# A change to a kernel

A Trainium2 kernel in raw Bass. Each change is traced through the code before it is run; then its result is given, and at the end why.

## The inputs

The reference program's inputs, by name, type and shape:

~~~text
x: float32 [4, 512, 256]
ctx_768: float32 [4, 64, 192]
g_xattn: float32 [2]
g_ffn: float32 [2]
L0_xattn_Wq: float32 [256, 256]
L0_xattn_bq: float32 [256]
L0_xattn_Wk: float32 [192, 256]
L0_xattn_bk: float32 [256]
L0_xattn_Wv: float32 [192, 256]
L0_xattn_bv: float32 [256]
L0_xattn_Wo: float32 [256, 256]
L0_xattn_bo: float32 [256]
L0_ffn_Wg: float32 [8, 256]
L0_ffn_bg: float32 [8]
L0_ffn_w1: float32 [8, 512, 256]
L0_ffn_w2: float32 [8, 256, 256]
L1_xattn_w_q: float32 [256, 1024]
L1_xattn_w_k: float32 [192, 1024]
L1_xattn_w_v: float32 [192, 1024]
L1_xattn_w_out: float32 [1024, 256]
L1_xattn_b_out: float32 [256]
L1_ffn_Win: float32 [256, 64]
L1_ffn_bin_: float32 [64]
L1_ffn_W1: float32 [64, 16]
L1_ffn_b1: float32 [64, 16]
L1_ffn_W2: float32 [64, 16]
L1_ffn_b2: float32 [64]
L1_ffn_Wout: float32 [64, 256]
L1_ffn_bout: float32 [256]
~~~

## The kernel

This version passes the check below. Parts that the changes do not touch are left out, as marked.

~~~python
from contextlib import ExitStack
import numpy as np
import concourse.bass as bass
from concourse import mybir
ALU = mybir.AluOpType
ACT = mybir.ActivationFunctionType
AX = mybir.AxisListType
F32 = mybir.dt.float32
F32R = mybir.dt.float32r
I32 = mybir.dt.int32
U32 = mybir.dt.uint32
ds = bass.ds
P = 128
B, S, C = 4, 512, 256
KV, CK = 64, 192
KP = CK // 2
NTOK = B * S
TILES = NTOK // P
TPB = S // P
KC = C // P
H = 16
PAIRS = H // 2
D0 = C // H
D1 = 64
HK = H * KV
CLAMP = 10000.0
EPS = 1e-5
NE, TOPK = 8, 2
# ... lines 29 to 32 left out
VW = D0 + 1
# ... lines 34 to 55 left out
def gated_blocks(nc, x, ctxt, wq0, wk0, wv0, wo0, wg, w1, w2, wqt1, wk1, wv1, wo1, fwin, fwout, rows, out):
    top = ExitStack()
    with top:
        def sbuf(name, shape, dt=F32):
            return top.enter_context(nc.sbuf_tensor(name, shape, dt))
        xres = sbuf("xres", [P, TILES, C])
# ... lines 62 to 68 left out
        def c(name):
            return cst[:, COL[name][0]:COL[name][1]]
        with ExitStack() as ffn:
            w1l = ffn.enter_context(nc.sbuf_tensor("ffn0_w1_lo", [P, NE * KC, 2 * FF], F32R))
            w2l = ffn.enter_context(nc.sbuf_tensor("ffn0_w2_lo", [P, NE * 2, C], F32R))
            w_in = ffn.enter_context(nc.semaphore("ffn0_w_in"))
# ... lines 75 to 80 left out
def attention0(nc, c, x, ctxt, wq0, wk0, wv0, wo0, rows, xres, xn_dram, cst, gates, mhalf, wg, w1, w2, w1l, w2l, w_in, lg):
    with ExitStack() as keep:
        def sbuf(name, shape, dt=F32, on=keep):
            return on.enter_context(nc.sbuf_tensor(f"a0_{name}", shape, dt))
        bkh, bkl = (sbuf(f"blockk_{s}", [P, B, KC, 8 * KV], F32R) for s in ("hi", "lo"))
        bvh, bvl = (sbuf(f"blockv_{s}", [P, B * PAIRS, 2 * VW], F32R) for s in ("hi", "lo"))
# ... lines 87 to 89 left out
        wghl = sbuf("wg_hi_lo", [P, KC, 2 * NE], F32R)
        mean, rstd = sbuf("ln_mean_var", [P, TILES, 2]), sbuf("ln_rstd", [P, TILES])
# ... lines 92 to 94 left out
def prepare0(nc, c, x, ctxt, wq0, wk0, wv0, wo0, rows, xres, cst, gates, mhalf,
             bkh, bkl, bvh, bvl, wqh, wql, woh, wol, bos, wg, wghl, mean, rstd, w1, w2, w1l, w2l, w_in):
    with ExitStack() as ctx:
        def sbuf(name, shape, dt=F32):
            return ctx.enter_context(nc.sbuf_tensor(f"kv0_{name}", shape, dt))
        def sem(name):
            return ctx.enter_context(nc.semaphore(f"kv0_{name}"))
# ... lines 102 to 106 left out
        kf, vf = sbuf("k_full", [P, KC, B * KV]), sbuf("v_full", [P, B, C])
        kh, kl = sbuf("k_hi", [P, KC, B * KV]), sbuf("k_lo", [P, KC, B * KV])
        wgr = sbuf("wg_raw", [P, KC, NE])
        st, ve = sbuf("ln_stats", [P, TILES, 6]), sbuf("ln_var_eps", [P, TILES])
        psk = ctx.enter_context(nc.psum_tensor("kv0_psk", [P, KC, 512], F32))
        psv = ctx.enter_context(nc.psum_tensor("kv0_psv", [P, 2, 512], F32))
        cst_in, ctx_in, wk_in, wv_in, wq_in, wo_in = (sem(n) for n in (
            "cst_in", "ctx_in", "wk_in", "wv_in", "wq_in", "wo_in"))
        x_in = [sem(f"x_in{b}") for b in range(B)]
# ... lines 116 to 122 stand in the diff
        with nc.Block() as block:
            @block.sync
            def _(sp):
# ... lines 126 to 134 left out
                sp.dma_start(wgr[:], wg.rearrange("(k p) e -> p k e", p=P)).then_inc(wg_in, 16)
# ... lines 136 to 139 left out
            def _(pool):
                pool.memset(mhalf[:], -0.5)
                pool.memset(bvh[:].bitcast(F32), 0.0).then_inc(cleared, 1)
                pool.memset(bvl[:].bitcast(F32), 0.0).then_inc(cleared, 1)
                pool.wait_ge(cleared, 2)
                pool.memset(bvh[0:KV, :, D0:VW].bitcast(F32), 1.0).then_inc(cleared, 1)
                pool.memset(bvh[KV:P, :, VW + D0:2 * VW].bitcast(F32), 1.0).then_inc(cleared, 1)
                pool.wait_ge(cleared, 4)
                for g in range(KC):
                    pool.wait_ge(kv_lo, g + 1)
                    pool.wait_ge(cst_in, 16)
# ... lines 151 to 157 stand in the diff
            def _(act):
                for raw, hi, _, loaded in weights[:2]:
                    act.wait_ge(loaded, 16)
                    act.copy(hi[:], raw[:]).then_inc(his, 1)
# ... lines 162 to 164 left out
                for raw, hi, _, loaded in weights[2:]:
                    act.wait_ge(loaded, 1 if loaded is wo_scaled else 16)
                    act.copy(hi[:], raw[:]).then_inc(his, 1)
                for g in range(KC):
                    act.wait_ge(k_full, g + 1)
                    act.copy(kh[:, g, :].bitcast(F32R), kf[:, g, :]).then_inc(kv_hi, 1)
                act.wait_ge(cleared, 4)
                for h in range(2):
                    act.wait_ge(v_full, 2)
                    act.copy(bvh[h * KV:(h + 1) * KV, :, h * VW:h * VW + D0],
                             vf[h * KV:(h + 1) * KV].rearrange("p b (j h d) -> p (b j) h d", h=2, d=D0)[:, :, h, :]).then_inc(kv_hi, 1)
                act.wait_ge(wg_in, 16)
                act.copy(wghl[:, :, 0:NE], wgr[:]).then_inc(wg_hi, 1)
            @block.vector
            def _(dve):
                for n, (raw, hi, lo, _) in enumerate(weights):
                    if raw is wos:
                        dve.wait_ge(wo_in, 16)
                        dve.wait_ge(gate_done, 2)
                        dve.tensor_scalar(wos[:], wor[:], gates[:, 0:1], None, ALU.mult).then_inc(wo_scaled, 1)
# ... lines 185 to 187 left out
                    dve.tensor_tensor(lo[:], raw[:], hi[:].bitcast(F32), ALU.subtract).then_inc(los, 1)
# ... lines 189 to 194 left out
                for g in range(KC):
                    dve.wait_ge(k_ready, g + 1)
                    dve.wait_ge(cst_in, 16)
                    dve.tensor_scalar(kf[:, g, :], psk[:, g, 0:B * KV], c("bk")[:, g:g + 1], D0 ** -0.5,
                                      ALU.add, ALU.mult).then_inc(k_full, 1)
                for v2 in range(2):
                    dve.wait_ge(v_ready, v2 + 1)
                    dve.tensor_tensor(vf[:, 2 * v2:2 * v2 + 2, :], psv[:, v2, :].rearrange("p (b c) -> p b c", b=2),
                                      c("bv").rearrange("p (o c) -> p o c", o=1).broadcast_to([P, 2, C]), ALU.add).then_inc(v_full, 1)
                for g in range(KC):
                    dve.wait_ge(kv_hi, g + 1)
                    dve.tensor_tensor(kl[:, g, :], kf[:, g, :], kh[:, g, :], ALU.subtract).then_inc(kv_lo, 1)
# ... lines 207 to 220 stand in the diff
                for t in range(TILES):
                    dve.wait_ge(lnst, t + 1)
                    dve.bn_aggr(mean[:, t, :], st[:, t, :]).then_inc(lnmv, 1)
# ... lines 224 to 230 stand in the diff
                for g in range(KC):
                    n = 0
                    for k in range(2):
                        m = slice(g * P, (g + 1) * P)
                        for l, r in split3(wkh[:, k, m], wkl[:, k, m], cth[:, k, :], ctl[:, k, :]):
                            mm = nc.tensor.matmul(psk[:, g, 0:B * KV], l, r, start=(n == 0), stop=(n == 2 * PASSES - 1))
# ... lines 237 to 249 left out
def attend0(nc, c, xres, xn_dram, mhalf, bkh, bkl, bvh, bvl, wqh, wql, woh, wol, bos, wghl, mean, rstd, lg):
    with ExitStack() as ctx:
        def sbuf(name, shape, dt=F32):
            return ctx.enter_context(nc.sbuf_tensor(f"att0_{name}", shape, dt))
        def sem(name):
            return ctx.enter_context(nc.semaphore(f"att0_{name}"))
        def bank(name, n=1):
            return ctx.enter_context(nc.psum_tensor(f"att0_{name}", [P, n, 512], F32))
        st, mv = sbuf("ln_stats", [P, 2, 6]), sbuf("ln_mean_var", [P, 2, 2])
        ve, rs = sbuf("ln_var_eps", [P, 2]), sbuf("ln_rstd", [P, 2])
        xn = sbuf("xn", [P, 2, 2, C])
# ... lines 261 to 263 left out
        sc = sbuf("scores", [P, 2, HK])
        mx = sbuf("score_max", [P, 2, H])
        ph, pl = sbuf("pt_hi", [P, 2, HK], F32R), sbuf("pt_lo", [P, 2, HK], F32R)
        rc = sbuf("recip", [P, 2, H])
        on = sbuf("o_norm", [P, 2, C])
        oh, ol = sbuf("ot_hi", [P, 2, C], F32R), sbuf("ot_lo", [P, 2, C], F32R)
        ps_s, ps_p = bank("ps_scores", 2), bank("ps_pt", 2)
        ps_o, ps_x, ps_q, ps_m = bank("ps_pv"), bank("ps_xt"), bank("ps_q"), bank("ps_oy")
        (xt_ready, q_ready, s_ready, pt_ready, pv_ready, ot_ready, y_ready) = (sem(n) for n in (
            "xt_ready", "q_ready", "scores_ready", "pt_ready", "pv_ready", "ot_ready", "y_ready"))
        (xhi, qhi, expd, phi, ohi) = (sem(n) for n in ("xt_hi_done", "q_hi_done", "exp_done", "pt_hi_done", "ot_hi_done"))
        (copied,) = (sem("scores_copied"),)
        (xlo, qsum, clipd, maxd, plo, recd, normd, olo, resd) = (sem(n) for n in (
            "xt_lo_done", "q_biased", "clipped", "max_done", "pt_lo_done", "recip_done", "o_normed", "ot_lo_done", "residual_done"))
        lnve, lndone, lnrs = sem("ln_next_ve"), [sem("ln_out"), sem("ln_next_out")], sem("ln_next_rstd")
        logits, lg_part = sem("logits_ready"), sem("lg_part")
        stored = [sem("xn_next_stored0"), sem("xn_next_stored1")]
        (cent, qlo, xbias) = (sem(n) for n in ("centred", "q_lo_done", "bias_added"))
# ... lines 282 to 287 left out
        with nc.Block() as block:
# ... lines 289 to 300 left out
            def _(pe):
# ... lines 302 to 308 left out
                def scores(t, p):
# ... lines 310 to 325 left out
                def transpose_x(u, p):
                    if live(u):
                        pe.wait_ge(lndone[0], u + 1)
                    if live(u - NEXT):
                        pe.wait_ge(lndone[1], u - NEXT + 1)
                    for h in range(2)[halves(u)]:
                        for k in range(KC):
                            mm = nc.tensor.transpose(ps_x[:, 0, h * C + k * P:h * C + (k + 1) * P], xn[:, p, h, k * P:(k + 1) * P], ident)
                    mm.then_inc(xt_ready, 1)
# ... lines 335 to 376 left out
            def _(act):
                def copy_scores(t, p):
                    act.wait_ge(s_ready, t + 1)
                    if not isinstance(t, int) or t > 1:
                        act.wait_ge(pt_ready, 2 * t - 2)
                    act.copy(sc[:, p, :].rearrange("p (a n) -> p a n", a=2), ps_s[:]).then_inc(copied, 1)
                def x_high(t, p):
                    act.wait_ge(xt_ready, t + 1)
                    hs = halves(t)
                    act.copy(xh[:, p, hs, :], ps_x[:, 0, :].rearrange("p (h c) -> p h c", h=2)[:, hs, :]).then_inc(xhi, 1)
                def probs_high(t, p):
# ... lines 388 to 396 left out
                def exponential(t, p):
# ... lines 398 to 406 left out
            def _(pool):
# ... lines 408 to 410 left out
                def centre(t, p):
                    pool.wait_ge(maxd, t + 1)
                    s3 = sc[:, p, :].rearrange("p (h k) -> p h k", k=KV)
                    pool.tensor_tensor(s3, s3, mx[:, p, :].rearrange("p (h o) -> p h o", o=1).broadcast_to([P, H, KV]),
                                       ALU.subtract).then_inc(cent, 1)
                    xt = xres[:, ds(t, 1), :].rearrange("p o c -> p (o c)")
                    pool.tensor_tensor(xt, xt, bos[:], ALU.add).then_inc(xbias, 1)
# ... lines 418 to 426 left out
            def _(dve):
# ... lines 428 to 449 left out
                def probs_low(t, p):
                    for half in range(2):
                        hs = slice(half * 512, (half + 1) * 512)
                        dve.wait_ge(phi, 2 * t + half + 1)
                        dve.tensor_tensor(pl[:, p, hs], ps_p[:, half, :], ph[:, p, hs].bitcast(F32), ALU.subtract).then_inc(plo, 1)
                def x_low(t, p):
                    dve.wait_ge(xhi, t + 1)
                    hs = halves(t)
                    dve.tensor_tensor(xl[:, p, hs, :], ps_x[:, 0, :].rearrange("p (h c) -> p h c", h=2)[:, hs, :],
                                      xh[:, p, hs, :].bitcast(F32), ALU.subtract).then_inc(xlo, 1)
# ... lines 460 to 473 left out
                def residual(t, p):
# ... lines 475 to 493 left out
        def sbuf(name, shape, dt=F32):
            return ctx.enter_context(nc.sbuf_tensor(f"ffn0_{name}", shape, dt))
# ... lines 496 to 501 left out
def route(nc, c, w1h, w1l, w2h, w2l, w_in, eid, token, lg0, gates, slots, wsel):
    with ExitStack() as ctx:
        def sbuf(name, shape, dt=F32):
            return ctx.enter_context(nc.sbuf_tensor(f"route_{name}", shape, dt))
        def sem(name):
            return ctx.enter_context(nc.semaphore(f"route_{name}"))
# ... lines 508 to 517 left out
        cnt = sbuf("counts", [P, NE]); cnti = sbuf("counts_int", [P, NE], I32); ntl = sbuf("tiles_of_expert", [P, NE])
        endt, startt = sbuf("end_tile", [P, NE]), sbuf("start_slot", [P, NE])
        ge = sbuf("item_past_end", [P, ITEMS, NE]); eidf = sbuf("item_expert_f", [P, ITEMS])
        d21, ez, zp1, inv = (sbuf(n, [P, TILES]) for n in ("gap", "gap_exp", "denominator", "inverse"))
        slotf = sbuf("slot_f", [P, NB])
        sloti, itemf, placef = sbuf("slot_item_int", [P, NB], I32), sbuf("slot_item", [P, NB]), sbuf("slot_place", [P, NB])
        is_item, tok_item = sbuf("is_item", [P, NB, ITEMS]), sbuf("token_in_item", [P, NB, ITEMS], F32R)
        is_place = sbuf("is_place", [P, NB, P], F32R)
# ... lines 526 to 532 stand in the diff
            return a.rearrange("p (t e) -> p t e", e=NE)
        def over_e(a):
            return a.rearrange("p (t o) -> p t o", o=1).broadcast_to([P, TILES, NE])
        def over_t(a):
            return a.rearrange("p (o e) -> p o e", o=1).broadcast_to([P, TILES, NE])
        with nc.Block() as block:
# ... lines 539 to 549 left out
            def _(act):
                act.wait_ge(w_in, 32 * NE)
                for e in range(NE):
# ... lines 553 to 555 left out
                    act.copy(w1h[:, e * KC:(e + 1) * KC, :], w1l[:, e * KC:(e + 1) * KC, :].bitcast(F32)).then_inc(whi, 1)
                    act.copy(w2h[:, e * 2:(e + 1) * 2, :], w2l[:, e * 2:(e + 1) * 2, :].bitcast(F32)).then_inc(whi, 1)
            @block.gpsimd
            def _(pool):
                for e in range(NE):
# ... lines 561 to 567 stand in the diff
                def link(ins):
                    steps[0] += 1
                    ins.then_inc(step, 1)
                    dve.wait_ge(step, steps[0])
                dve.tensor_copy(trir[:], c("tri"))
                dve.tensor_copy(onesr[:], c("ones"))
                for n in range(TOPK):
                    link(dve.tensor_reduce(top[n][:], te(lg[n][:]), AX.X, ALU.max))
                    link(dve.tensor_tensor(te(key[n][:]), te(lg[n][:]), over_e(top[n][:]), ALU.is_equal))
                    link(dve.tensor_tensor(te(key[n][:]), te(key[n][:]), over_t(c("rev")), ALU.mult))
# ... lines 578 to 581 left out
                dve.tensor_tensor(maskr[:], oneh[0][:], oneh[1][:], ALU.add).then_inc(chosen, 1)
                dve.tensor_tensor(d21[:], top[1][:], top[0][:], ALU.subtract).then_inc(gap, 1)
# ... lines 584 to 626 left out
def run_experts(nc, c, w1h, w1l, w2h, w2l, eid, token, xn_dram, ys_dram, second):
    with ExitStack() as ctx:
        def sbuf(name, shape, dt=F32):
            return ctx.enter_context(nc.sbuf_tensor(f"moe_{name}", shape, dt))
        def sem(name):
            return ctx.enter_context(nc.semaphore(f"moe_{name}"))
# ... lines 633 to 643 left out
        (xt_ready, xhi, xlo, h_ready, silud, hidden, at_ready, ahi, alo, y_ready, y_copied) = (sem(n) for n in (
            "xt_ready", "xt_hi_done", "xt_lo_done", "h_ready", "silu_done", "hidden_done", "at_ready", "at_hi_done",
            "at_lo_done", "y_ready", "y_copied"))
# ... lines 647 to 655 left out
        def turns(eng, stages, first, last):
            def body(i, par):
                for stage, d in stages:
                    if exists(i + d) and (d != -LAG or not isinstance(i, int) or i + d < ROWS2):
                        stage(i + d, (par + d) % 2)
            staged(eng, body, first, 6, ITEMS - 4, last)
        with nc.Block() as block:
# ... lines 663 to 672 left out
            def _(pool):
                for j in range(ITEMS):
# ... lines 675 to 685 left out
                    if r >= 0:
                        hi, lo, raw = (second.kq, second.vo)[r % 2]
# ... lines 688 to 693 left out
                def transpose_x(j, p):
                    pe.wait_ge(x_in[p], (j // 2 + 1) * 16)
                    for k in range(KC):
                        mm = nc.tensor.transpose(ps_x[:, p, k * P:(k + 1) * P], xg[:, p, k * P:(k + 1) * P], c("ident"))
                    mm.then_inc(xt_ready, 1)
# ... lines 699 to 731 left out
            def _(act):
                def x_high(j, p):
                    act.wait_ge(xt_ready, j + 1)
                    act.copy(xh[:, p, :], ps_x[:, p, 0:C]).then_inc(xhi, 1)
# ... lines 736 to 746 left out
                def second_high(r, p):
                    hi, _, raw = (second.kq, second.vo)[p]
# ... lines 749 to 757 left out
            def _(dve):
                def x_low(j, p):
                    dve.wait_ge(xhi, j + 1)
                    dve.tensor_tensor(xl[:, p, :], ps_x[:, p, 0:C], xh[:, p, :].bitcast(F32), ALU.subtract).then_inc(xlo, 1)
# ... lines 762 to 770 left out
        def sbuf(name, shape, dt=F32):
            return keep.enter_context(nc.sbuf_tensor(f"a1_{name}", shape, dt))
# ... lines 773 to 780 left out
class SecondWeights:
# ... lines 782 to 784 left out
    def place(self):
        def sbuf(stack, name, shape, dt=F32R):
            return stack.enter_context(self.nc.sbuf_tensor(f"second_{name}", shape, dt, side="right"))
        def split(stack, name, shape):
            hi, lo = (sbuf(stack, f"{name}_{h}", shape) for h in ("hi", "lo"))
# ... lines 790 to 798 left out
        for pair, narrow, wide in ((self.kq, wk1, wqt1), (self.vo, wv1, wo1)):
# ... lines 800 to 804 left out
def fold(nc, c, second, kq, vo, ys_dram, xres, gates, slots, wsel, fh, fl, bos):
# ... lines 806 to 808 left out
    with ExitStack() as ctx:
        def sbuf(name, shape, dt=F32):
            return ctx.enter_context(nc.sbuf_tensor(f"{tag}_{name}", shape, dt))
        def sem(name):
            return ctx.enter_context(nc.semaphore(f"{tag}_{name}"))
# ... lines 814 to 821 left out
        (cleared, kv_ready, kvhi, kvlo, f_ready, fhi, flo, comb) = (sem(n) for n in (
            "cleared", "kv_ready", "kv_hi_done", "kv_lo_done", "f_ready", "f_hi_done", "f_lo_done", "combined"))
# ... lines 824 to 832 left out
        with nc.Block() as block:
# ... lines 834 to 842 left out
            def _(act):
                def projected_high(j):
# ... lines 845 to 849 left out
                    for h in range(2):
                        src, dst = projected(th, j % 2, h)
                        act.activation(dst, src, ACT.Copy, scale=D1 ** -0.5 if keys else 1.0).then_inc(kvhi, 1)
                def folded_high(j):
                    for m in range(2):
                        act.wait_ge(f_ready, 2 * j + m + 1)
                        src, dst = folded(fh, j, m)
# ... lines 857 to 866 left out
            def _(dve):
# ... lines 868 to 872 left out
                def projected_low(j):
                    for h in range(2):
                        dve.wait_ge(kvhi, 2 * j + h + 1)
                        src, dst = projected(tl, j % 2, h)
                        _, hi = projected(th, j % 2, h)
                        dve.scalar_tensor_tensor(out=dst, in0=src, scalar=D1 ** -0.5 if keys else 1.0, in1=hi.bitcast(F32),
                                                 op0=ALU.mult, op1=ALU.subtract).then_inc(kvlo, 1)
                def folded_low(j):
                    for m in range(2):
                        dve.wait_ge(fhi, 2 * j + m + 1)
                        src, dst = folded(fl, j, m)
                        _, hi = folded(fh, j, m)
# ... lines 885 to 943 left out
def attend1(nc, c, xres, mhalf, ah, al, bh, bl, bos):
    with ExitStack() as ctx:
        def sbuf(name, shape, dt=F32):
            return ctx.enter_context(nc.sbuf_tensor(f"att1_{name}", shape, dt))
        def sem(name):
            return ctx.enter_context(nc.semaphore(f"att1_{name}"))
        def bank(name, *n):
            return ctx.enter_context(nc.psum_tensor(f"att1_{name}", [P, *n, 512], F32))
        st, mv = sbuf("ln_stats", [P, 2, 6]), sbuf("ln_mean_var", [P, 2, 2])
        ve, rs = sbuf("ln_var_eps", [P, 2]), sbuf("ln_rstd", [P, 2])
        xn = sbuf("xn", [P, 2, C])
        xh, xl = sbuf("xt_hi", [P, 2, C], F32R), sbuf("xt_lo", [P, 2, C], F32R)
        sc = sbuf("scores", [P, 2, HK])
        mx, sm, rc = (sbuf(n, [P, 2, H]) for n in ("score_max", "exp_sum", "recip"))
        ph, pl = sbuf("pt_hi", [P, HK], F32R), sbuf("pt_lo", [P, HK], F32R)
# ... lines 959 to 967 stand in the diff
            return a.rearrange("p (h k) -> p h k", k=KV)
        def turns(eng, stages, first, last):
            def body(i, par):
                for stage, d in stages:
                    if live(i + d):
                        stage(i + d, (par + d) % 2)
            staged(eng, body, first, 6, 12, last)
        with nc.Block() as block:
            @block.tensor
            def _(pe):
                def transpose_probs(t, p):
                    pe.wait_ge(normd, t + 1)
                    for j in range(PAIRS):
                        mm = nc.tensor.transpose(ps_p[:, j // 4, (j % 4) * P:(j % 4 + 1) * P], sc[:, p, j * P:(j + 1) * P], c("ident"))
                        if j % 4 == 3:
                            mm.then_inc(pt_ready, 1)
# ... lines 984 to 990 stand in the diff
                            rh, rl = (w[:, k, ds(t // TPB, 1), half * 512:(half + 1) * 512].rearrange("p o n -> p (o n)") for w in (ah, al))
                            for l, r in split3(xh[:, p, k * P:(k + 1) * P], xl[:, p, k * P:(k + 1) * P], rh, rl):
                                mm = nc.tensor.matmul(ps_s[:, p, half, :], l, r, start=(n == 0), stop=(n == KC * PASSES - 1))
                                n += 1
                    mm.then_inc(s_ready, 1)
                def transpose_x(t, p):
                    pe.wait_ge(lndone, t + 1)
                    for k in range(KC):
                        mm = nc.tensor.transpose(ps_x[:, 0, k * P:(k + 1) * P], xn[:, p, k * P:(k + 1) * P], c("ident"))
                    mm.then_inc(xt_ready, 1)
                def outputs(t, p):
                    pe.wait_ge(plo, 2 * t + 2)
                    if not isinstance(t, int) or t > 0:
                        pe.wait_ge(resd, t)
                    n = 0
                    for j in range(PAIRS):
                        rh, rl = (w[:, ds(t // TPB, 1), j, :].rearrange("p o n -> p (o n)") for w in (bh, bl))
                        for l, r in split3(ph[:, j * P:(j + 1) * P], pl[:, j * P:(j + 1) * P], rh, rl):
# ... lines 1009 to 1017 stand in the diff
                def probs_high(t, p):
                    for half in range(2):
                        act.wait_ge(pt_ready, 2 * t + half + 1)
                        if half == 0 and (not isinstance(t, int) or t > 0):
                            act.wait_ge(y_ready, t)
                        act.copy(ph[:, half * 512:(half + 1) * 512], ps_p[:, half, :]).then_inc(phi, 1)
# ... lines 1024 to 1030 stand in the diff
                    pool.wait_ge(lnve, t + 1)
                    pool.tensor_tensor(rs[:, p:p + 1], ve[:, p:p + 1], mhalf[:], ALU.pow).then_inc(lnrs, 1)
# ... lines 1033 to 1044 stand in the diff
                    return xres[:, ds(t, 1), :].rearrange("p o c -> p (o c)")
                def stats(t, p):
                    dve.bn_stats(st[:, p, :], tile_of(t))
                    dve.drain()
                    dve.bn_aggr(mv[:, p, :], st[:, p, :])
                    dve.drain()
                    dve.tensor_scalar(ve[:, p:p + 1], mv[:, p, 1:2], EPS, None, ALU.add).then_inc(lnve, 1)
                def layer_norm(t, p):
                    dve.wait_ge(lnrs, t + 1)
                    dve.tensor_scalar(xn[:, p, :], tile_of(t), mv[:, p, 0:1], rs[:, p:p + 1], ALU.subtract, ALU.mult).then_inc(lndone, 1)
                def x_low(t, p):
                    dve.wait_ge(xhi, t + 1)
                    dve.tensor_tensor(xl[:, p, :], ps_x[:, 0, 0:C], xh[:, p, :].bitcast(F32), ALU.subtract).then_inc(xlo, 1)
                def sums(t, p):
                    dve.wait_ge(expd, t + 1)
                    dve.tensor_reduce(sm[:, p, :], heads(sc[:, p, :]), AX.X, ALU.add).then_inc(sumd, 1)
                    dve.wait_ge(sumd, t + 1)
                    dve.reciprocal(rc[:, p, :], sm[:, p, :]).then_inc(recd, 1)
                def probs_low(t, p):
                    for half in range(2):
# ... lines 1065 to 1081 stand in the diff
            return ctx.enter_context(nc.sbuf_tensor(f"mlp_{name}", shape, dt))
# ... lines 1083 to 1097 stand in the diff
        ps_y = ctx.enter_context(nc.psum_tensor("mlp_ps_y", [P, 2, 512], F32))
        w_in, gated, whi, wlo, ubias = sem("w_in"), sem("wout_gated_done"), sem("w_hi_done"), sem("w_lo_done"), sem("unit_bias_done")
# ... lines 1100 to 1105 stand in the diff
                sp.dma_start(wi[0][:], fwin.rearrange("(k p) n -> p k n", p=P)).then_inc(w_in, 16)
                sp.dma_start(wo[0][:], fwout.rearrange("p (k n) -> p k n", k=KC)).then_inc(w_in, 16)
                for b in range(B):
                    sp.wait_ge(resd, 2 * (b + 1))
                    sp.dma_start(out[b].rearrange("(t p) c -> p t c", p=P), xres[:, b * TPB:(b + 1) * TPB, :]).then_inc(stored, 16)
                sp.wait_ge(stored, 16 * B)
# ... lines 1112 to 1124 stand in the diff
                act.copy(wi[1][:], wi[0][:]).then_inc(whi, 1)
                act.wait_ge(gated, 3)
                act.copy(wo[1][:], wos[:]).then_inc(whi, 1)
                def x_high(b):
                    act.wait_ge(xt_ready, b + 1)
# ... lines 1130 to 1151 stand in the diff
                dve.tensor_scalar(bos[:], c("fbout"), gates[:, 3:4], None, ALU.mult).then_inc(gated, 1)
                dve.tensor_scalar(t1[:], c("fw1"), c("fbin"), None, ALU.mult).then_inc(ubias, 1)
                dve.wait_ge(ubias, 1)
                dve.tensor_tensor(ub[:], t1[:], c("fb1"), ALU.add).then_inc(ubias, 1)
                dve.wait_ge(w_in, 32)
                dve.tensor_scalar(wos[:], wo[0][:], gates[:, 3:4], None, ALU.mult).then_inc(gated, 2)
                dve.wait_ge(whi, 1)
                dve.tensor_tensor(wi[2][:], wi[0][:], wi[1][:].bitcast(F32), ALU.subtract).then_inc(wlo, 1)
                dve.wait_ge(whi, 2)
                dve.tensor_tensor(wo[2][:], wos[:], wo[1][:].bitcast(F32), ALU.subtract).then_inc(wlo, 1)
                def stats(b):
                    for t in range(b * TPB, (b + 1) * TPB):
                        dve.bn_stats(st[:, t, :], xres[:, t, :]).then_inc(lnst, 1)
                    for t in range(b * TPB, (b + 1) * TPB):
                        dve.wait_ge(lnst, t + 1)
                        dve.bn_aggr(mv[:, t, :], st[:, t, :]).then_inc(lnmv, 1)
# ... lines 1168 to 1197 stand in the diff
                def residual(b):
                    dve.wait_ge(xbias, b + 1)
                    for q in range(2):
                        dve.wait_ge(y_ready, 2 * b + q + 1)
                        xt = xres[:, b * TPB + 2 * q:b * TPB + 2 * q + 2, :]
# ... lines 1203 to 1221 stand in the diff
            def _(pe):
                def transpose_x(b):
                    pe.wait_ge(lndone, TPB * (b + 1))
                    for u in range(TPB):
                        for k in range(KC):
                            mm = nc.tensor.transpose(ps_x[:, k, u * P:(u + 1) * P], xn[:, b % 2, u, k * P:(k + 1) * P], c("ident"))
                    mm.then_inc(xt_ready, 1)
                def sums(b):
                    pe.wait_ge(xlo, b + 1)
                    if b >= 2:
                        pe.wait_ge(relud, UN * (b - 1))
                    n = 0
                    for k in range(KC):
                        for l, r in split3(wi[1][:, k, :], wi[2][:, k, :], xh[:, b % 2, k, :], xl[:, b % 2, k, :]):
                            mm = nc.tensor.matmul(ps_s[:, b % 2, :], l, r, start=(n == 0), stop=(n == KC * PASSES - 1))
                            n += 1
                    mm.then_inc(s_ready, 1)
                def outputs(b):
                    pe.wait_ge(glo, b + 1)
                    if b >= 1:
                        pe.wait_ge(resd, 2 * b)
                    for u in range(TPB):
                        us = slice(u * P, (u + 1) * P)
                        rh, rl = (w[:].rearrange("p k n -> p (k n)") for w in wo[1:])
                        for n, (l, r) in enumerate(split3(gh[:, b % 2, us], gl[:, b % 2, us], rh, rl)):
# ... lines 1247 to 1261 stand in the diff
    p = np.arange(P)
    def rep(a):
        return np.broadcast_to(np.reshape(a, (1, -1)), (P, np.size(a)))
# ... lines 1265 to 1302 left out
~~~

## The check

Each version is built for the chip and then run in the instruction-level simulator with its race detector on. The run must end, and the outputs must be finite and agree with the reference within bounds. A version can fail by a data race, a semaphore race, a deadlock, NaN or inf, wrong values, a read of memory that it has not written, or a refusal by the build. The simulator fills memory that was never written with NaN and refuses most reads of bytes that still belong to an earlier tile. The race detector takes semaphore waits and drains, with what follows from them, as order. Queue order serves between TensorE's matmuls and transposes, except in the row-tile case below; on another engine it does not order a compute instruction's write after an earlier compute instruction's read, whatever the distance. It also counts as data races, when nothing orders them, two engines on one PSUM bank and 32-partition quadrant, reads included; two matmuls from different row tiles of one tiling mode into one bank and quadrant; and two Pool instructions in which different Q7 cores both read or both write the same 16 partitions, the cores being counted from each operand's start partition. A wait on an engine's compute instruction covers its earlier compute instructions. Most reads of SBUF or PSUM bytes last written under another tensor's name are refused, padding included.

## Change 1, to the kernel above

~~~diff
--- before.py
+++ after.py
@@ -116,7 +116,7 @@
         gate_done, his, los = sem("gate_done"), sem("his"), sem("los")
         k_ready, v_ready, k_full, v_full = sem("k_ready"), sem("v_ready"), sem("k_full"), sem("v_full")
         kv_hi, kv_lo, wo_scaled = sem("kv_hi"), sem("kv_lo"), sem("wo_scaled_done")
-        cleared, block_done, wg_in, wg_hi, wg_lo = (sem(n) for n in ("cleared", "block_done", "wg_in", "wg_hi_done", "wg_lo_done"))
+        cleared, wg_in, wg_hi = sem("cleared"), sem("wg_in"), sem("wg_hi_done")
         lnst, lnmv, lnve, lnrs = (sem(n) for n in ("ln_stats_done", "ln_mv_done", "ln_ve_done", "ln_rstd_done"))
         weights = [(ctr, cth, ctl, ctx_in), (wkr, wkh, wkl, wk_in), (wvr, wvh, wvl, wv_in),
                    (wqr, wqh, wql, wq_in), (wos, woh, wol, wo_scaled)]
@@ -151,7 +151,7 @@
                     pool.tensor_tensor(bkl[:, :, g, :].rearrange("p b (h k) -> p b h k", k=KV),
                                        kl[:, g, :].rearrange("p (b o k) -> p b o k", o=1, k=KV).broadcast_to([P, B, 8, KV]),
                                        c("mask").rearrange("p (o h q) -> p o h q", o=1, q=1).broadcast_to([P, B, 8, KV]),
-                                       ALU.mult).then_inc(block_done, 1)
+                                       ALU.mult)
                 pool.wait_ge(lnve, 1)
                 pool.tensor_tensor(rstd[:], ve[:], mhalf[:].broadcast_to([P, TILES]), ALU.pow).then_inc(lnrs, 1)
             @block.scalar
@@ -207,14 +207,14 @@
                     dve.tensor_tensor(bkh[:, :, g, :].rearrange("p b (h k) -> p b h k", k=KV),
                                       kh[:, g, :].rearrange("p (b o k) -> p b o k", o=1, k=KV).broadcast_to([P, B, 8, KV]),
                                       c("mask").rearrange("p (o h q) -> p o h q", o=1, q=1).broadcast_to([P, B, 8, KV]),
-                                      ALU.mult).then_inc(block_done, 1)
+                                      ALU.mult)
                 dve.wait_ge(cleared, 4)
                 for h in range(2):
                     dve.wait_ge(kv_hi, KC + h + 1)
                     rs = slice(h * KV, (h + 1) * KV)
                     dve.tensor_tensor(bvl[rs, :, h * VW:h * VW + D0],
                                       vf[rs].rearrange("p b (j h d) -> p (b j) h d", h=2, d=D0)[:, :, h, :],
-                                      bvh[rs, :, h * VW:h * VW + D0].bitcast(F32), ALU.subtract).then_inc(block_done, 1)
+                                      bvh[rs, :, h * VW:h * VW + D0].bitcast(F32), ALU.subtract)
                 for t in range(TILES):
                     dve.wait_ge(x_in[t // TPB], 16)
                     dve.bn_stats(st[:, t, :], xres[:, t, :]).then_inc(lnst, 1)
@@ -224,7 +224,7 @@
                 dve.wait_ge(lnmv, TILES)
                 dve.tensor_scalar(ve[:], mean[:, :, 1], EPS, None, ALU.add).then_inc(lnve, 1)
                 dve.wait_ge(wg_hi, 1)
-                dve.tensor_tensor(wghl[:, :, NE:2 * NE], wgr[:], wghl[:, :, 0:NE].bitcast(F32), ALU.subtract).then_inc(wg_lo, 1)
+                dve.tensor_tensor(wghl[:, :, NE:2 * NE], wgr[:], wghl[:, :, 0:NE].bitcast(F32), ALU.subtract)
             @block.tensor
             def _(pe):
                 pe.wait_ge(los, 1 + 4 + 1)
@@ -526,7 +526,7 @@
         ps_r = ctx.enter_context(nc.psum_tensor("route_ps_rank", [P, 512], F32))
         ps_c = ctx.enter_context(nc.psum_tensor("route_ps_totals", [P, 512], F32))
         ps_t = ctx.enter_context(nc.psum_tensor("route_ps_token", [P, 512], F32))
-        whi, wlo = sem("w_hi_done"), sem("w_lo_done")
+        whi = sem("w_hi_done")
         step, gap, gexp, chosen, rank, placed, inverted = (sem(n) for n in (
             "route_step", "gap_ready", "gap_exp_done", "chosen_ready", "rank_ready", "placed", "inverted"))
         def te(a):
@@ -561,7 +561,7 @@
                     for n, (hi, lo, w) in enumerate(((w1h, w1l, KC), (w2h, w2l, 2))):
                         es = slice(e * w, (e + 1) * w)
                         pool.wait_ge(whi, 2 * e + n + 1)
-                        pool.tensor_tensor(lo[:, es, :], lo[:, es, :].bitcast(F32), hi[:, es, :].bitcast(F32), ALU.subtract).then_inc(wlo, 1)
+                        pool.tensor_tensor(lo[:, es, :], lo[:, es, :].bitcast(F32), hi[:, es, :].bitcast(F32), ALU.subtract)
             @block.vector
             def _(dve):
                 steps = [0]
@@ -959,9 +959,9 @@
         ps_s, ps_p = bank("ps_scores", 2, 2), bank("ps_pt", 2)
         ps_x, ps_y = bank("ps_xt", 1), bank("ps_y", 1)
         (xt_ready, s_ready, pt_ready, y_ready, xhi, phi, expd, lnve, lnrs, lndone, xlo, maxd, cent, sumd, recd, plo,
-         resd, xbias, normd) = (sem(n) for n in (
+         resd, xbias, normd, copied) = (sem(n) for n in (
              "xt_ready", "scores_ready", "pt_ready", "y_ready", "xt_hi_done", "pt_hi_done", "exp_done", "ln_ve_done", "ln_rstd_done", "ln_done", "xt_lo_done", "max_done", "centred", "sum_done", "recip_done",
-             "pt_lo_done", "residual_done", "bias_added", "probs_normed"))
+             "pt_lo_done", "residual_done", "bias_added", "probs_normed", "scores_copied"))
         def wide(a):
             return a.rearrange("p (h o) -> p h o", o=1).broadcast_to([P, H, KV])
         def heads(a):
@@ -984,7 +984,7 @@
                 def scores(t, p):
                     pe.wait_ge(xlo, t + 1)
                     if not isinstance(t, int) or t > 1:
-                        pe.wait_ge(cent, t - 1)
+                        pe.wait_ge(copied, t - 1)
                     for half in range(2):
                         n = 0
                         for k in range(KC):
@@ -1009,9 +1009,14 @@
                             mm = nc.tensor.matmul(ps_y[:, 0, 0:C], l, r, start=(n == 0), stop=(n == PAIRS * PASSES - 1))
                             n += 1
                     mm.then_inc(y_ready, 1)
-                turns(pe, ((transpose_probs, -2), (scores, 0), (outputs, -2), (transpose_x, 1)), -1, TILES + 2)
+                turns(pe, ((transpose_probs, -2), (scores, 0), (outputs, -2), (transpose_x, 2)), -2, TILES + 2)
             @block.scalar
             def _(act):
+                def copy_scores(t, p):
+                    act.wait_ge(s_ready, t + 1)
+                    if not isinstance(t, int) or t > 1:
+                        act.wait_ge(pt_ready, 2 * t - 2)
+                    act.copy(sc[:, p, :].rearrange("p (a n) -> p a n", a=2), ps_s[:, p]).then_inc(copied, 1)
                 def exponential(t, p):
                     act.wait_ge(cent, t + 1)
                     act.activation(sc[:, p, :], sc[:, p, :], ACT.Exp).then_inc(expd, 1)
@@ -1024,7 +1029,7 @@
                 def x_high(t, p):
                     act.wait_ge(xt_ready, t + 1)
                     act.copy(xh[:, p, :], ps_x[:, 0, 0:C]).then_inc(xhi, 1)
-                turns(act, ((exponential, -1), (probs_high, -2), (x_high, 1)), -1, TILES + 2)
+                turns(act, ((x_high, 1), (probs_high, -2), (exponential, -1), (copy_scores, 0)), -1, TILES + 2)
             @block.gpsimd
             def _(pool):
                 def rstd(t, p):
@@ -1033,12 +1038,15 @@
                 def normalise(t, p):
                     pool.wait_ge(recd, t + 1)
                     pool.tensor_tensor(heads(sc[:, p, :]), heads(sc[:, p, :]), wide(rc[:, p, :]), ALU.mult).then_inc(normd, 1)
+                def centre(t, p):
+                    pool.wait_ge(maxd, t + 1)
+                    pool.tensor_tensor(heads(sc[:, p, :]), heads(sc[:, p, :]), wide(mx[:, p, :]), ALU.subtract).then_inc(cent, 1)
                 def bias(t, p):
                     pool.wait_ge(s_ready, t + 1)
                     pool.wait_ge(lnrs, 1)
                     xt = xres[:, ds(t, 1), :].rearrange("p o c -> p (o c)")
                     pool.tensor_tensor(xt, xt, bos[:], ALU.add).then_inc(xbias, 1)
-                turns(pool, ((normalise, -1), (rstd, 2), (bias, 0)), -2, TILES + 1)
+                turns(pool, ((normalise, -1), (centre, 0), (rstd, 3), (bias, 0)), -3, TILES + 1)
             @block.vector
             def _(dve):
                 def tile_of(t):
@@ -1065,17 +1073,14 @@
                         hs = slice(half * 512, (half + 1) * 512)
                         dve.wait_ge(phi, 2 * t + half + 1)
                         dve.tensor_tensor(pl[:, hs], ps_p[:, half, :], ph[:, hs].bitcast(F32), ALU.subtract).then_inc(plo, 1)
-                def centre(t, p):
-                    dve.wait_ge(s_ready, t + 1)
-                    s3 = ps_s[:, p].rearrange("p a (h k) -> p (a h) k", k=KV)
-                    dve.tensor_reduce(mx[:, p, :], s3, AX.X, ALU.max).then_inc(maxd, 1)
-                    dve.wait_ge(maxd, t + 1)
-                    dve.tensor_tensor(heads(sc[:, p, :]), s3, wide(mx[:, p, :]), ALU.subtract).then_inc(cent, 1)
+                def maxima(t, p):
+                    dve.wait_ge(copied, t + 1)
+                    dve.tensor_reduce(mx[:, p, :], heads(sc[:, p, :]), AX.X, ALU.max).then_inc(maxd, 1)
                 def residual(t, p):
                     dve.wait_ge(y_ready, t + 1)
                     dve.wait_ge(xbias, t + 1)
                     dve.tensor_tensor(tile_of(t), ps_y[:, 0, 0:C], tile_of(t), ALU.add).then_inc(resd, 1)
-                turns(dve, ((sums, -1), (probs_low, -2), (stats, 2), (centre, 0), (residual, -2), (layer_norm, 2), (x_low, 1)), -2, TILES + 2)
+                turns(dve, ((residual, -3), (x_low, 1), (probs_low, -2), (layer_norm, 2), (sums, -1), (maxima, 0), (stats, 3)), -3, TILES + 3)
 def mlp1(nc, c, fwin, fwout, xres, gates, mhalf, out):
     with ExitStack() as ctx:
         def sbuf(name, shape, dt=F32):
@@ -1083,15 +1088,18 @@
         def sem(name):
             return ctx.enter_context(nc.semaphore(f"mlp_{name}"))
         UN = INNER // 2
+        UP = 3
+        UV = UN - UP
+        HALF = S // 2
         st, mv = sbuf("ln_stats", [P, TILES, 6]), sbuf("ln_mean_var", [P, TILES, 2])
-        ve, rs = sbuf("ln_var_eps", [P, TILES]), sbuf("ln_rstd", [P, TILES])
+        ve, rs, shift = sbuf("ln_var_eps", [P, TILES]), sbuf("ln_rstd", [P, TILES]), sbuf("ln_shift", [P, TILES])
         xn = sbuf("xn", [P, 2, TPB, C])
         xh, xl = sbuf("xt_hi", [P, 2, KC, S], F32R), sbuf("xt_lo", [P, 2, KC, S], F32R)
         wi, wo = ([sbuf(f"{n}_raw", [P, KC, w]), sbuf(f"{n}_hi", [P, KC, w], F32R), sbuf(f"{n}_lo", [P, KC, w], F32R)]
                   for n, w in (("win", P), ("wout", P)))
         wos, bos, ub, t1 = sbuf("wout_gated", [P, KC, P]), sbuf("bout_gated", [P, C]), sbuf("unit_bias", [P, UN]), sbuf("w1_bin", [P, UN])
         hb = sbuf("units", [P, 2, UN, S])
-        g = sbuf("g", [P, 2, S])
+        g, gp = sbuf("g", [P, 2, S]), sbuf("g_of_gpsimd", [P, 2, S])
         gh, gl = sbuf("g_hi", [P, 2, S], F32R), sbuf("g_lo", [P, 2, S], F32R)
         ps_x = ctx.enter_context(nc.psum_tensor("mlp_ps_xt", [P, KC, 512], F32))
         ps_s = ctx.enter_context(nc.psum_tensor("mlp_ps_s", [P, 2, 512], F32))
@@ -1100,6 +1108,7 @@
         (lnst, lnmv, lnve, lnrs, lndone, xt_ready, xhi, xlo, s_ready, relud, acc, ghi, glo, y_ready, resd, xbias, stored) = (sem(n) for n in (
             "ln_stats_done", "ln_mv_done", "ln_ve_done", "ln_rstd_done", "ln_done", "xt_ready", "xt_hi_done", "xt_lo_done",
             "s_ready", "relu_done", "accumulated", "g_hi_done", "g_lo_done", "y_ready", "residual_done", "bias_added", "stored"))
+        pacc, summed, lnshift = sem("accumulated_on_gpsimd"), sem("g_summed"), sem("ln_shift_done")
         with nc.Block() as block:
             @block.sync
             def _(sp):
@@ -1112,13 +1121,34 @@
             @block.gpsimd
             def _(pool):
                 pool.wait_ge(gated, 3)
-                for b in range(B):
+                def rstd(b):
                     bt = slice(b * TPB, (b + 1) * TPB)
                     pool.wait_ge(lnve, b + 1)
                     pool.tensor_tensor(rs[:, bt], ve[:, bt], mhalf[:].broadcast_to([P, TPB]), ALU.pow).then_inc(lnrs, 1)
+                def bias(b):
+                    bt = slice(b * TPB, (b + 1) * TPB)
                     pool.wait_ge(lndone, TPB * (b + 1))
                     pool.tensor_tensor(xres[:, bt, :], xres[:, bt, :], bos[:].rearrange("p (o c) -> p o c", o=1).broadcast_to([P, TPB, C]),
                                        ALU.add).then_inc(xbias, 1)
+                def accumulate(b):
+                    p = b % 2
+                    for n in range(UP):
+                        pool.wait_ge(relud, b * UN + n + 1)
+                        if n == 0:
+                            if b >= 2:
+                                pool.wait_ge(summed, 2 * (b - 1))
+                            pool.tensor_scalar(gp[:, p, :], hb[:, p, n, :], c("fw2")[:, n:n + 1], None, ALU.mult).then_inc(pacc, 1)
+                        else:
+                            pool.wait_ge(pacc, b * UP + n)
+                            pool.scalar_tensor_tensor(out=gp[:, p, :], in0=hb[:, p, n, :], scalar=c("fw2")[:, n:n + 1], in1=gp[:, p, :],
+                                                      op0=ALU.mult, op1=ALU.add).then_inc(pacc, 1)
+                for b in range(3):
+                    rstd(b)
+                for b in range(B):
+                    bias(b)
+                    accumulate(b)
+                    if b + 3 < B:
+                        rstd(b + 3)
             @block.scalar
             def _(act):
                 act.wait_ge(w_in, 32)
@@ -1130,22 +1160,34 @@
                     if b >= 2:
                         act.wait_ge(s_ready, b - 1)
                     act.copy(xh[:, b % 2], ps_x[:]).then_inc(xhi, 1)
+                def layer_norm(b):
+                    act.wait_ge(lnshift, b + 1)
+                    if b >= 2:
+                        act.wait_ge(xt_ready, b - 1)
+                    for u in range(TPB):
+                        t = b * TPB + u
+                        act.activation(xn[:, b % 2, u, :], xres[:, t, :], ACT.Identity, bias=shift[:, t:t + 1], scale=rs[:, t:t + 1]).then_inc(lndone, 1)
                 def g_high(b):
-                    act.wait_ge(acc, UN * (b + 1))
+                    act.wait_ge(summed, 2 * (b + 1))
                     act.copy(gh[:, b % 2, :], g[:, b % 2, :]).then_inc(ghi, 1)
+                layer_norm(0)
                 x_high(0)
+                layer_norm(1)
                 act.wait_ge(ubias, 2)
                 for b in range(B):
-                    if b + 1 < B:
-                        x_high(b + 1)
-                    if b >= 1:
-                        g_high(b - 1)
                     act.wait_ge(s_ready, b + 1)
                     if b >= 2:
-                        act.wait_ge(acc, UN * (b - 1))
+                        act.wait_ge(acc, 2 * UV * (b - 1))
+                        act.wait_ge(pacc, UP * (b - 1))
                     for u in range(UN):
                         act.activation(hb[:, b % 2, u, :], ps_s[:, b % 2, :], ACT.Relu, bias=ub[:, u:u + 1],
                                        scale=c("fw1")[:, u:u + 1]).then_inc(relud, 1)
+                        if u == 1 and b >= 1:
+                            g_high(b - 1)
+                        if u == 3 and b + 1 < B:
+                            x_high(b + 1)
+                    if b + 2 < B:
+                        layer_norm(b + 2)
                 g_high(B - 1)
             @block.vector
             def _(dve):
@@ -1168,30 +1210,37 @@
                     bt = slice(b * TPB, (b + 1) * TPB)
                     dve.wait_ge(lnmv, TPB * (b + 1))
                     dve.tensor_scalar(ve[:, bt], mv[:, bt, 1], EPS, None, ALU.add).then_inc(lnve, 1)
-                def layer_norm(b):
+                def shifts(b):
+                    bt = slice(b * TPB, (b + 1) * TPB)
                     dve.wait_ge(lnrs, b + 1)
-                    if b >= 2:
-                        dve.wait_ge(xt_ready, b - 1)
-                    for u in range(TPB):
-                        t = b * TPB + u
-                        dve.tensor_scalar(xn[:, b % 2, u, :], xres[:, t, :], mv[:, t, 0:1], rs[:, t:t + 1], ALU.subtract, ALU.mult).then_inc(lndone, 1)
+                    dve.scalar_tensor_tensor(out=shift[:, bt], in0=mv[:, bt, 0], scalar=-1.0, in1=rs[:, bt],
+                                             op0=ALU.mult, op1=ALU.mult).then_inc(lnshift, 1)
                 def x_low(b):
                     dve.wait_ge(xhi, b + 1)
                     if b >= 2:
                         dve.wait_ge(s_ready, b - 1)
                     dve.tensor_tensor(xl[:, b % 2], ps_x[:], xh[:, b % 2].bitcast(F32), ALU.subtract).then_inc(xlo, 1)
-                def accumulate(b):
+                def accumulate(b, units):
                     p = b % 2
-                    for u in range(UN):
+                    for u in units:
                         dve.wait_ge(relud, b * UN + u + 1)
-                        if u == 0:
-                            if b >= 2:
-                                dve.wait_ge(glo, b - 1)
-                            dve.tensor_scalar(g[:, p, :], hb[:, p, 0, :], c("fw2")[:, 0:1], c("fb2"), ALU.mult, ALU.add).then_inc(acc, 1)
-                        else:
-                            dve.wait_ge(acc, b * UN + u)
-                            dve.scalar_tensor_tensor(out=g[:, p, :], in0=hb[:, p, u, :], scalar=c("fw2")[:, u:u + 1], in1=g[:, p, :],
-                                                     op0=ALU.mult, op1=ALU.add).then_inc(acc, 1)
+                        for h in range(2):
+                            hs = slice(h * HALF, (h + 1) * HALF)
+                            if u == UP:
+                                if b >= 2:
+                                    dve.wait_ge(glo, b - 1)
+                                dve.tensor_scalar(g[:, p, hs], hb[:, p, u, hs], c("fw2")[:, u:u + 1], c("fb2"), ALU.mult, ALU.add).then_inc(acc, 1)
+                            else:
+                                dve.wait_ge(acc, 2 * (b * UV + u - UP - 1) + h + 1)
+                                dve.scalar_tensor_tensor(out=g[:, p, hs], in0=hb[:, p, u, hs], scalar=c("fw2")[:, u:u + 1], in1=g[:, p, hs],
+                                                         op0=ALU.mult, op1=ALU.add).then_inc(acc, 1)
+                def sum_parts(b):
+                    p = b % 2
+                    dve.wait_ge(pacc, UP * (b + 1))
+                    for h in range(2):
+                        hs = slice(h * HALF, (h + 1) * HALF)
+                        dve.wait_ge(acc, 2 * UV * (b + 1) - 1 + h)
+                        dve.tensor_tensor(g[:, p, hs], g[:, p, hs], gp[:, p, hs], ALU.add).then_inc(summed, 1)
                 def g_low(b):
                     dve.wait_ge(ghi, b + 1)
                     dve.tensor_tensor(gl[:, b % 2, :], g[:, b % 2, :], gh[:, b % 2, :].bitcast(F32), ALU.subtract).then_inc(glo, 1)
@@ -1203,19 +1252,25 @@
                         dve.tensor_tensor(xt, ps_y[:, q, :].rearrange("p (t c) -> p t c", t=2), xt, ALU.add).then_inc(resd, 1)
                 stats(0)
                 stats(1)
-                layer_norm(0)
+                shifts(0)
+                stats(2)
+                shifts(1)
                 x_low(0)
+                shifts(2)
                 for b in range(B):
-                    if b + 1 < B:
-                        layer_norm(b + 1)
-                        x_low(b + 1)
                     if b >= 1:
                         g_low(b - 1)
-                    if b + 2 < B:
-                        stats(b + 2)
-                    accumulate(b)
+                    accumulate(b, range(UP, UP + 1))
+                    if b + 1 < B:
+                        x_low(b + 1)
+                    accumulate(b, range(UP + 1, UN))
+                    if b + 3 < B:
+                        stats(b + 3)
                     if b >= 1:
                         residual(b - 1)
+                    sum_parts(b)
+                    if b + 3 < B:
+                        shifts(b + 3)
                 g_low(B - 1)
                 residual(B - 1)
             @block.tensor
@@ -1247,15 +1302,17 @@
                             mm = nc.tensor.matmul(ps_y[:, u // 2, (u % 2) * C:(u % 2 + 1) * C], l, r, start=(n == 0), stop=(n == PASSES - 1))
                         if u % 2:
                             mm.then_inc(y_ready, 1)
+                transpose_x(0)
                 pe.wait_ge(wlo, 2)
-                transpose_x(0)
                 sums(0)
+                transpose_x(1)
                 for b in range(B):
-                    if b + 1 < B:
-                        transpose_x(b + 1)
-                        sums(b + 1)
                     if b >= 1:
                         outputs(b - 1)
+                    if b + 1 < B:
+                        sums(b + 1)
+                    if b + 2 < B:
+                        transpose_x(b + 2)
                 outputs(B - 1)
 def packed_rows(i):
     f = np.float32
~~~

### Trace

**Step 1. Hunks in order.**
- prepare0: `block_done`, `wg_lo` and their increments go. bkl, bkh, bvl and the low half of `wghl` are still written.
- route: `wlo` and its increment go.
- attend1: a semaphore `copied` is added. `scores` waits on it instead of `cent`, and `transpose_x` moves from +1 to +2.
- attend1, ScalarE: `copy_scores` moves ps_s to sc, and the stages are reordered.
- attend1, Pool: `centre` is added and `rstd` moves to +3.
- attend1, VectorE: `maxima` replaces `centre`, `residual` moves to -3, `stats` to +3, and the range widens.
- mlp1: adds `shift`, `gp`, `pacc`, `summed`, `lnshift`. LayerNorm moves to ScalarE, three units go to Pool, g is handled in halves, and all four schedules are reordered.

**Step 2. Removed increments.** Could a wait still need one? No printed line of prepare0 or route waits on `block_done`, `wg_lo` or `wlo`. The hidden parts of those blocks cannot be inspected. The names are no longer defined there, and later readers sit beyond the block's end, as they did before.

**Step 3. attend1, ps_s and sc.** `scores(t)` writes the two banks of ps_s[p] after `copied >= t-1`. That count is `copy_scores(t-2)`, now the only ps_s reader, so t=2 needs 1. `copy_scores(t)` waits `pt_ready >= 2t-2`; for t=2 that is 2, both halves of `transpose_probs(0)`. For t=15 it is 28, which ends tile 13. Shapes: [P,2,512] into HK=1024. The chain on sc is copied, maxd, cent, expd, recd, normd, pt_ready, each waited by the next user. mx, sm and rc of tile t-2 are freed through normd and pt_ready before `copied` of tile t.

**Step 4. ps_x with one bank.** `transpose_x(i+2)` runs in turn i, but `scores(i)` only waits `xlo >= i+1`. Is `x_low(i+1)` still reading ps_x? `transpose_x(i+2)` waits `lndone >= i+3`. VectorE's turn is residual(i-3), x_low(i+1), probs_low(i-2), layer_norm(i+2), so that increment covers x_low(i+1), which itself waited on `xhi`. In turn -1, layer_norm(1) follows x_low(0). The new order of VectorE stages is what closes this.

**Step 5. Other pairs in attend1.**
- xn: layer_norm(i+2) overwrites the slot read by transpose_x(i). x_low(i+1) before it implies xt_ready i+2, later than that read.
- xh, xl: x_high(i+1) waits for transpose_x(i+1), issued after scores(i-1) on TensorE, and matmuls complete in program order.
- mv: stats(i+3) overwrites what layer_norm(i+1) read. Queue order alone would not serve. x_low(i+1) in the same turn waited xhi, xt_ready, lndone i+2, which completes that read.
- rs: rstd(i+3) waits `lnve` i+4, after layer_norm(i+1) on VectorE. ve was read by rstd(i+1), which layer_norm(i+1) awaited. st is protected by the drains.
- xres: bias(t) waits `s_ready`, hence xlo t+1, hence layer_norm(t) and stats(t).
- ps_y and pl: outputs(t) waits `resd >= t`. probs_high(t) waits `y_ready >= t`, and probs_low follows phi.
- ps_p: transpose_probs(t) follows outputs(t-1), which waited `plo >= 2t`.

**Step 6. Deadlock in attend1.** In turn i, TensorE's first two stages need normd from Pool turn i-1 and xlo from VectorE turn i-1. ScalarE needs xt_ready from turn i-1, then pt_ready, cent (turn i-1) and s_ready. VectorE needs y_ready from turn i-1, then xhi, phi, lnrs from Pool turn i-1, expd and copied. Outputs(i-2) needs residual(i-3), first on VectorE in turn i. Pool waits on VectorE of the same turn, and nothing in that turn waits back on it. Starts: stats(0) and rstd(0) at -3, layer_norm(0) and transpose_x(0) at -2, x_high(0) at -1. End: exclusive TILES+3 gives residual(15) at i=18. In the loop from 6 to 12, tile i+3 stays below 16. `staged` itself is hidden.

**Step 7. mlp1 start.** ScalarE makes both weight copies before layer_norm(0), so VectorE's whi waits clear. VectorE: stats 0 and 1, shifts(0) with lnrs 1, stats(2), shifts(1), x_low(0), shifts(2). Pool issues rstd 0 to 2 first. layer_norm(0) gives lndone 4, then transpose_x(0), x_high(0), x_low(0), sums(0), and transpose_x(1) with lndone 8. ps_x is free because sums(0) waited xlo 1. `shift` is written as -mean·rs before `lnshift`, and Identity computes rs·x + shift. The Trainium skill gives ACTIVATE `func(scale * in + bias)` with [P,1] pointers, so the value matches.

**Step 8. mlp1 turns, B=4.** Turn 0: relu units 0 to 3, x_high(1) with xt_ready 2, x_low(1), sums(1). stats(3) precedes shifts(3), and Pool's rstd(3) follows accumulate(0), which needs only relud. Then layer_norm(2), and transpose_x(2) with lndone 12. Turn 1: g_high(0) with summed 2, g_low(0), outputs(0), residual(0), all without a cycle. Turn 3: x_high(4) is skipped, and g_high(3), outputs(3), residual(3) end it. INNER is hidden; the schedule needs UN above 3.

**Step 9. Counts and buffers.** acc has 2·UV per block. Unit u half h waits 2(bUV+u-UP-1)+h+1, the same half of the previous unit. sum_parts waits 2UV(b+1)-1 and 2UV(b+1), the last unit's halves. hb is reused after acc 2UV(b-1) and pacc UP(b-1), so both readers are done. gp is reused after summed 2(b-1). g waits `glo >= b-1`. Could g_high(2) overwrite gh[0] under outputs(0)? It waits summed 6, from sum_parts(2) after residual(1), which needed y_ready 4, so that read is done. gl follows likewise. xn waits xt_ready b-1. Pool bias(b) waits lndone 4(b+1), past every xres read. fb2 is added once.

**Step 10. Legality and space.** Pool's new operands are all SBUF and start at partition 0, so each core keeps its partitions. The skill has no line against `scalar_tensor_tensor` on Pool. gp adds 4096 bytes and shift 64; the other named mlp buffers except hb come to about 50 KiB, and hb adds 4 KiB per unit.

**Step 11. Weighing.** No printed line shows a failure. The riskiest access is the transpose into the single ps_x bank two tiles ahead, closed by `pe.wait_ge(lndone, t + 1)` with x_low ahead of layer_norm. What remains is hidden `staged`, INNER and Pool's acceptance of the fused operation. The forecast is a pass.

Verdict before the run: it passes the check (chance of passing: 86 in 100).

### Result

The version was refused by the build.

~~~text
ValueError: I-6330: Engine Pool is invalid for TensorScalarPtr instruction. Must be DVE. A scalar_tensor_tensor runs only on the Vector engine (DVE), and the compiler refuses the program. Use nc.vector.scalar_tensor_tensor
  line 80, in gated_blocks: mlp1(nc, c, fwin, fwout, xres, gates, mhalf, out)
  line 1121, in mlp1: @block.gpsimd
  line 1149, in _: accumulate(b)
  line 1143, in accumulate: pool.scalar_tensor_tensor(out=gp[:, p, :], in0=hb[:, p, n, :], scalar=c("fw2")[:, n:n + 1], in1=gp[:, p, :],
~~~

## Trying a fix

The build stops with I-6330: Pool is invalid for the TensorScalarPtr instruction made by `scalar_tensor_tensor`, which runs only on VectorE. The traceback leads from `mlp1` to line 1143, the `else` arm of the Pool `accumulate`, first reached at b=0, n=1. Change 1 added that call for units 1 and 2. The `tensor_scalar` of n=0 was issued before it without complaint, and the other printed fused calls are on VectorE. A repair can keep units 0 to 2 on Pool, splitting each fused step into a product and an addition, with a counted wait between them. The product can replace `hb[:, p, n, :]` itself: VectorE starts at unit UP=3, so only Pool reads that unit. A separate semaphore leaves every `pacc` count unchanged.

~~~diff
--- before.py
+++ after.py
@@ -1110,4 +1110,5 @@
             "s_ready", "relu_done", "accumulated", "g_hi_done", "g_lo_done", "y_ready", "residual_done", "bias_added", "stored"))
         pacc, summed, lnshift = sem("accumulated_on_gpsimd"), sem("g_summed"), sem("ln_shift_done")
+        pscaled = sem("scaled_on_gpsimd")
         with nc.Block() as block:
             @block.sync
@@ -1140,7 +1141,8 @@
                             pool.tensor_scalar(gp[:, p, :], hb[:, p, n, :], c("fw2")[:, n:n + 1], None, ALU.mult).then_inc(pacc, 1)
                         else:
+                            pool.tensor_scalar(hb[:, p, n, :], hb[:, p, n, :], c("fw2")[:, n:n + 1], None, ALU.mult).then_inc(pscaled, 1)
+                            pool.wait_ge(pscaled, b * (UP - 1) + n)
                             pool.wait_ge(pacc, b * UP + n)
-                            pool.scalar_tensor_tensor(out=gp[:, p, :], in0=hb[:, p, n, :], scalar=c("fw2")[:, n:n + 1], in1=gp[:, p, :],
-                                                      op0=ALU.mult, op1=ALU.add).then_inc(pacc, 1)
+                            pool.tensor_tensor(gp[:, p, :], hb[:, p, n, :], gp[:, p, :], ALU.add).then_inc(pacc, 1)
                 for b in range(3):
                     rstd(b)
~~~

Pool now issues only forms that it already issued before the refusal. `pscaled` rises by 2 per block, so n=1 and n=2 wait for 2b+1 and 2b+2. The in-place product follows `relud`, and ScalarE reuses the unit only after `pacc` reaches UP*(b-1), which covers both new instructions. No SBUF is added, only one semaphore. Any extra rounding is small. The remaining risk is a fault in the long schedule change that the refusal hid, or the size of the left-out buffers. Chance of passing: 85 in 100.

The patched version stopped with an error in the simulator.

~~~text
RuntimeError: Attempt to update semaphore #127 mlp_scaled_on_gpsimd but uncleared and last updated by kv0_ln_rstd_done
~~~

### A second try, on top of the first

The first fault is gone, since the build now accepts Pool's split form, but the patch fell short: its extra semaphore `pscaled` got number 127, last updated as `kv0_ln_rstd_done` and never cleared. prepare0 declares `lnrs` last of its printed semaphores, so its `ExitStack` likely frees that number first. Freed numbers are likely handed out again only once the fresh ones are used up, and `pscaled`, the last that mlp1 declares, was likely the first to need one. The repair can therefore order product and addition without another name. `pacc` can count both: one increment for n=0 and two for each of n=1 and n=2, hence 2*UP-1 = 5 per block. The waits of ScalarE and of `sum_parts` must count in fives too.

~~~diff
--- before.py
+++ after.py
@@ -1091,4 +1091,5 @@
         UP = 3
         UV = UN - UP
+        PC = 2 * UP - 1
         HALF = S // 2
         st, mv = sbuf("ln_stats", [P, TILES, 6]), sbuf("ln_mean_var", [P, TILES, 2])
@@ -1110,5 +1111,4 @@
             "s_ready", "relu_done", "accumulated", "g_hi_done", "g_lo_done", "y_ready", "residual_done", "bias_added", "stored"))
         pacc, summed, lnshift = sem("accumulated_on_gpsimd"), sem("g_summed"), sem("ln_shift_done")
-        pscaled = sem("scaled_on_gpsimd")
         with nc.Block() as block:
             @block.sync
@@ -1141,7 +1141,7 @@
                             pool.tensor_scalar(gp[:, p, :], hb[:, p, n, :], c("fw2")[:, n:n + 1], None, ALU.mult).then_inc(pacc, 1)
                         else:
-                            pool.tensor_scalar(hb[:, p, n, :], hb[:, p, n, :], c("fw2")[:, n:n + 1], None, ALU.mult).then_inc(pscaled, 1)
-                            pool.wait_ge(pscaled, b * (UP - 1) + n)
-                            pool.wait_ge(pacc, b * UP + n)
+                            pool.wait_ge(pacc, b * PC + 2 * n - 1)
+                            pool.tensor_scalar(hb[:, p, n, :], hb[:, p, n, :], c("fw2")[:, n:n + 1], None, ALU.mult).then_inc(pacc, 1)
+                            pool.wait_ge(pacc, b * PC + 2 * n)
                             pool.tensor_tensor(gp[:, p, :], hb[:, p, n, :], gp[:, p, :], ALU.add).then_inc(pacc, 1)
                 for b in range(3):
@@ -1181,5 +1181,5 @@
                     if b >= 2:
                         act.wait_ge(acc, 2 * UV * (b - 1))
-                        act.wait_ge(pacc, UP * (b - 1))
+                        act.wait_ge(pacc, PC * (b - 1))
                     for u in range(UN):
                         act.activation(hb[:, b % 2, u, :], ps_s[:, b % 2, :], ACT.Relu, bias=ub[:, u:u + 1],
@@ -1239,5 +1239,5 @@
                 def sum_parts(b):
                     p = b % 2
-                    dve.wait_ge(pacc, UP * (b + 1))
+                    dve.wait_ge(pacc, PC * (b + 1))
                     for h in range(2):
                         hs = slice(h * HALF, (h + 1) * HALF)
~~~

mlp1 declares as many semaphores as change 1 did, so number 127 should stay unused there. In a block `pacc` runs 1 for n=0, 2 and 3 for n=1, 4 and 5 for n=2; the waits 2n-1 and 2n fit, and blocks end at 5(b+1), as both readers expect. Risks are a wrong reading of how numbers are reused, should change 1 itself already need one, and a later fault in the schedules not reached so far. Chance of passing: 84 in 100.

The patched version passed the check.

The run confirms that Pool accepts the split form and that `pacc` can count it; the patched version was not run on a chip. The patch cures the fault and keeps units 0 to 2 on Pool, giving up only the fused step. The wait for `b * PC + 2 * n - 1` before the product is more order than needed, as the product touches only `hb`. How numbers are freed and reused is a guess that no printed line shows.

## Why change 1 failed

The deciding rule comes from the message: a `scalar_tensor_tensor` runs only on the Vector engine. Operands, shapes and counts play no part. Before the change the whole `accumulate` of mlp1 ran on VectorE.

The first try met a second rule: the simulator refuses an update to a semaphore number that still holds another name's uncleared updates. Counting product and addition on `pacc` avoids the extra name, and its two readers then have to count the products as well.

On a chip. The build refuses this version, so no program exists and nothing reaches a chip.

The trace in hindsight. Step 10 went wrong. It closed the new call with "The skill has no line against `scalar_tensor_tensor` on Pool", which takes the absence of a prohibition for permission. Checking memory and start partition did not establish that Pool has the instruction. Step 11 listed "Pool's acceptance of the fused operation" as remaining, yet still forecast a pass.

The printed code gave a warning, though not proof. Before the change, every printed `scalar_tensor_tensor` is on VectorE, as in `projected_low`, while the printed Pool instructions are `memset` and `tensor_tensor`. The change brings both `tensor_scalar` and the fused form to Pool for the first time in the printed lines; the patched version passed with the first of them.

Steps 1 and 2 list the semaphores that go and come without weighing the numbers they take. The change drops three, `block_done`, `wg_lo` and `wlo`, and adds four, `copied`, `pacc`, `summed` and `lnshift`. The patched version passed with that set, while one more name in mlp1 was refused.

Step 10's space figure is also loose: apart from `gp`, `shift`, `hb` and the two small [P, UN] buffers, the mlp buffers total 45,696 bytes, about 44.6 KiB, rather than about 50 KiB. The wait counts that step 9 gives for `acc` and `pacc` fit the fused form; in the patched version each block adds 5 to `pacc`.

To carry over. When a change moves elementwise work from VectorE to Pool, check each instruction form against what Pool accepts, before its operands and semaphores. `scalar_tensor_tensor` is refused there, while a multiply and an add as two instructions, with a wait between them and the counts redone, passed the check. Where a repair needs one more wait, counting on an existing semaphore avoids taking another number.
